# A change to a kernel

A Trainium2 kernel in raw Bass. Each change is traced through the code before it is run; then its result is given, and at the end why.

## The inputs

From the reference program:

~~~python
kernel_name = 'mk_macaron_d1_jaxref_r8_90a7e0'
_drawn_inputs = setup_inputs
def setup_inputs(seed: int=0):
    np.random.seed(seed)
    _w = jnp.asarray
    def _L0_attn_setup():
        import jax, jax.numpy as jnp
        import numpy as np
        N_HEAD = 16
        EPS = 1e-05
        ROPE_BASE = 10000.0
        key = jax.random.key(seed)
        ks = jax.random.split(key, 6)
        B, T, C = (2, 256, 128)
        s = 0.02
        return {'x': jax.random.normal(ks[0], (B, T, C), dtype=jnp.float32), 'wq': jax.random.normal(ks[1], (C, C), dtype=jnp.float32) * s, 'wk': jax.random.normal(ks[2], (C, C), dtype=jnp.float32) * s, 'wv': jax.random.normal(ks[3], (C, C), dtype=jnp.float32) * s, 'wproj': jax.random.normal(ks[4], (C, C), dtype=jnp.float32) * s, 'g_rms': jnp.ones((C // N_HEAD,), dtype=jnp.float32)}
    _L0_attn_in = _L0_attn_setup()
    def _L0_ffn_setup():
        import jax, jax.numpy as jnp
        import numpy as np
        D_MODEL, D_FF, N_EXP = (128, 512, 8)
        key = jax.random.key(seed)
        ks = jax.random.split(key, 8)
        s = lambda fan_in: 1.0 / np.sqrt(fan_in)
        x = jax.random.normal(ks[0], (4, 256, D_MODEL), dtype=jnp.float32)
        Wr = jax.random.uniform(ks[1], (N_EXP, D_MODEL), jnp.float32, -s(D_MODEL), s(D_MODEL))
        br = jax.random.uniform(ks[2], (N_EXP,), jnp.float32, -s(D_MODEL), s(D_MODEL))
        W1 = jax.random.uniform(ks[3], (N_EXP, D_FF, D_MODEL), jnp.float32, -s(D_MODEL), s(D_MODEL))
        b1 = jax.random.uniform(ks[4], (N_EXP, D_FF), jnp.float32, -s(D_MODEL), s(D_MODEL))
        W2 = jax.random.uniform(ks[5], (N_EXP, D_MODEL, D_FF), jnp.float32, -s(D_FF), s(D_FF))
        b2 = jax.random.uniform(ks[6], (N_EXP, D_MODEL), jnp.float32, -s(D_FF), s(D_FF))
        return {'x': x, 'Wr': Wr, 'br': br, 'W1': W1, 'b1': b1, 'W2': W2, 'b2': b2}
    _L0_ffn_in = _L0_ffn_setup()
    _d = {'L0_attn_x': _L0_attn_in['x'], 'L0_attn_wq': _L0_attn_in['wq'], 'L0_attn_wk': _L0_attn_in['wk'], 'L0_attn_wv': _L0_attn_in['wv'], 'L0_attn_wproj': _L0_attn_in['wproj'], 'L0_attn_g_rms': _L0_attn_in['g_rms'], 'L0_ffn_Wr': _L0_ffn_in['Wr'], 'L0_ffn_br': _L0_ffn_in['br'], 'L0_ffn_W1': _L0_ffn_in['W1'], 'L0_ffn_b1': _L0_ffn_in['b1'], 'L0_ffn_W2': _L0_ffn_in['W2'], 'L0_ffn_b2': _L0_ffn_in['b2']}
    _x0 = _d['L0_attn_x']
    _d['L0_attn_x'] = jax.random.normal(jax.random.fold_in(jax.random.key(seed), 1), (16, 256, 128), dtype=_x0.dtype)
    del _x0
    return _d
def setup_inputs(seed=0):
    import zlib
    import numpy as np
    out = dict(_drawn_inputs(seed))
    spreads = {'L0_attn_g_rms': (1.0, 0.6)}
    factors = {'L0_attn_wq': 6.196, 'L0_attn_wk': 8.0, 'L0_attn_wv': 5.443, 'L0_attn_wproj': 5.307}
    for name, (base, spread) in spreads.items():
        noise = np.random.default_rng([zlib.crc32(name.encode()), seed]).standard_normal(out[name].shape)
        drawn = base * np.exp(spread * noise) if base else spread * noise
        out[name] = jnp.asarray(drawn.astype(out[name].dtype))
    for name, factor in factors.items():
        out[name] = (out[name] * factor).astype(out[name].dtype)
    return out
~~~

## The kernel

This version passes the check below. Parts that the changes do not touch are left out, as marked.

~~~python
import concourse.bass as bass
from concourse import mybir
from contextlib import ExitStack
import numpy as np
P = 128
SEQ_TILES = 2
N_SEQ = 16
N_TILES = N_SEQ * SEQ_TILES
T = SEQ_TILES * P
N_HEAD = 16
HD = P // N_HEAD
N_EXP = 8
# ... lines 13 to 15 left out
S_TILES = N_TILES + N_EXP - 1
# ... lines 17 to 21 left out
R_XS = 15
FIRST_XS = 7
R_WS = 3
R_YS = 6
# ... lines 26 to 29 left out
MAX_LEAD = 6
# ... lines 31 to 55 left out
ROW = P + 3
ROW_STEP = P + 16
CAP = N_TILES * P + P
R_X2 = 15
ROUTE_LOTS = ((0, 12), (12, 20), (20, 26), (26, 32))
LAST_LOT = len(ROUTE_LOTS) - 1
POOL_NORM_AT = {32: 0, 45: 1}
POOL_LOGITS_AT = {35: 0, 48: 1}
# ... lines 64 to 72 stand in the diff
STORE_AT.update({n: (2 * n - 98, 2 * n - 97) for n in range(55, 59)})
STORE_AT.update({n: (2 * n - 100, 2 * n - 99) for n in range(60, 63)})
TABLE_AT = 60
FULL = ROUTE_LOTS[LAST_LOT - 1][1] - N_EXP + 1
# ... lines 77 to 82 stand in the diff
LAST = {"norm": 3, "inverse": 5, "logits": 5, "hot": 6, "seen": 7, "rank": 9, "place": 8,
        "ends": 9, "gaps": 10, "experts": 11, "offsets": 12}
XN_AT = {-20: 0, -16: 1, -10: 2, -8: 3, -2: 4}
GATHER_STEP = [0, 1, 2, 3, 4, 5, 6, 9, 10, 13, 14, 17, 18, 21, 22, 25]
def program(nc, x, wqkvT, wpT, g_rms, wrT, br, w1T, b1, w2T, b2,
            ident, before, ones, expert_rank, tile_start, rope_cos, rope_sin, out):
# ... lines 89 to 92 left out
    slots = nc.dram_tensor("slots", [N_EXP * CAP + P, ROW], F32).ap()
# ... lines 94 to 99 left out
    with ctx:
# ... lines 101 to 104 left out
        def sem(name):
            return ctx.enter_context(nc.semaphore(name))
# ... lines 107 to 109 left out
        Sent = sb("Sent", [P, ROW])
# ... lines 111 to 122 left out
        I = sb("I", [P, P])
# ... lines 124 to 187 left out
        Xs2 = AtCol[:].rearrange("p b d i -> p (b d i)").bitcast(F32)[:, 0:R_X2 * ROW].rearrange("p (u r) -> p u r", r=ROW)
        Xr = sb("Xr", [P, 2, P])
        Pt = sb("Pt", [P, 2, GH, SEQ_TILES, T])
        Xs = Pt[:].rearrange("p u h c t -> p (u h c t)")[:, 0:R_XS * ROW].rearrange("p (u x) -> p u x", x=ROW)
# ... lines 192 to 197 left out
        Ys = sb("Ys", [P, R_YS, P])
# ... lines 199 to 207 left out
        Zero = sb("Zero", [P, HD])
# ... lines 209 to 219 left out
        PS = pb("PS", [P, 8, 512])
# ... lines 221 to 228 left out
        lgT_ps = sem("lgT_ps")
# ... lines 230 to 248 left out
        x2_in = [sem(f"x2_in{u}") for u in range(R_X2)]
# ... lines 250 to 264 left out
        at_tile = sem("at_tile")
        ids_ready = sem("ids_ready")
        tok_ps = sem("tok_ps")
        tok_ready = sem("tok_ready")
        rows_out = sem("rows_out")
        b1_ps = sem("b1_ps")
# ... lines 271 to 277 stand in the diff
        bs_ready = sem("bs_ready")
        xb_ready = sem("xb_ready")
        h_ps = sem("h_ps")
        hA_ready = sem("hA_ready")
        hB_ready = sem("hB_ready")
        y_ps = sem("y_ps")
# ... lines 284 to 290 stand in the diff
        xn_seq = sem("xn_seq")
        filled6 = sem("filled6")
        emptied6 = sem("emptied6")
        filled7 = sem("filled7")
        emptied7 = sem("emptied7")
        qkT_ps = sem("qkT_ps")
# ... lines 297 to 310 left out
        exp_ready = sem("exp_ready")
        rden_ready = sem("rden_ready")
        const_done = sem("const_done")
        block = ctx.enter_context(nc.Block())
        N_ALL = N_SEQ * N_GRP
        N_CONST = 20
# ... lines 317 to 324 left out
        for j in range(GROUPS[1], N_TILES):
            GATHER_AT.setdefault(GATHER_STEP[j - GROUPS[1]], []).append(j)
# ... lines 327 to 331 left out
        HIGH, LOW = ((0, slice(0, 3, 2)), (1, slice(0, 2))), ((0, 1), (1, 2))
        def group(m):
            return 0 <= m < N_ALL
        def seq(n, lead):
            b, r = divmod(n + lead, N_GRP)
            return b if r == 0 and 0 <= b < N_SEQ else -1
# ... lines 338 to 344 stand in the diff
        where, used = {}, {6: 0, 7: 0}
        def use(bank, *key):
            used[bank] += 1
            where[key] = bank, used[bank]
        def late(n):
            return 0 <= n and group(n + QKT_LEAD)
        for n in range(FIRST, END):
            swap = late(n) and n % 2 == 0
            if group(n - 1) and n % 2 == 0:
# ... lines 354 to 359 left out
            if group(n + QKT_LEAD) and n < 0:
# ... lines 361 to 381 left out
        def norm_seq(n, ahead=0):
            b = [b for b in range(N_SEQ) if n == N_GRP * b - (11 if b < 3 else 10) - ahead]
            return b[0] if b else -1
        def rank_bank(i):
            return bank_of("rank", i)
        def xt_bank(n):
            return n % 2 if n < SINGLE else 0
        def y_bank(n):
            return 6 + n % 2 if n < SINGLE else 1
        def tile_expert(k, t):
# ... lines 392 to 397 stand in the diff
            return TAIL_TILE <= n < S_TILES
        def count(first, n, u):
            return len([t for t in range(first, n + 1) if t % R_YS == u])
        @block.sync
        def _(sp):
            for dst, src in ((I, ident), (Wr, wrT)):
                sp.dma_start(dst[:], src).then_inc(turn_in, 16)
            for c in range(N_CHUNK):
                a, b = c * CH, (c + 1) * CH
                sp.dma_start(X[:, a:b, :], x_tiles[:, a:b, :]).then_inc(x_in[c], 16)
            for dst, src in ((Before, before), (Br, br.partition_broadcast(P)),
                             (Rank, expert_rank), (Start, tile_start.rearrange("a t -> (a t)").partition_broadcast(P))):
                sp.dma_start(dst[:], src).then_inc(route_in, 16)
            sp.dma_start(B1rows[:], b1.rearrange("(r p) -> r p", p=P)).then_inc(b1_in, 16)
            sp.dma_start(B2row, b2.unsqueeze(0)).then_inc(b2_in, 16)
            half = N_EXP * D_FF // 2
            sp.dma_start(W1[:, 0:half], w1T[:, 0:half]).then_inc(w1_in, 16)
            sp.wait_ge(const_done, N_CONST)
            sp.wait_ge(ln_shift, 1)
            for c in range(N_CHUNK):
                a, b = c * CH, (c + 1) * CH
                sp.dma_start(row_tiles[:, a:b, :], XX[:, a:b, :]).then_inc(rows_out, 16)
            sp.dma_start(W1[:, half:], w1T[:, half:]).then_inc(w1_in, 16)
            for a in (0, half):
                sp.dma_start(W2[:, a:a + half], w2T[:, a:a + half]).then_inc(w2_in, 16)
            def maxima_rows(b):
                sp.wait_ge(*emptied("nmaxT", b))
                for g in range(N_GRP):
                    sp.dma_start(QkT[SPLIT:P:32, (N_GRP * b + g) % R_QK, 0, :].bitcast(F32),
                                 NmaxT[g:P:32, b % 2, :].bitcast(F32)).then_inc(max_in[(N_GRP * b + g) % R_QK], 16)
            def late_loads():
                for dst, src in ((G8, g_rms.partition_broadcast(P)), (Cos, rope_cos), (Sin, rope_sin)):
                    sp.dma_start(dst[:], src).then_inc(rope_in, 16)
                sp.dma_start(Wqkv[:, 0:2 * P], wqkvT[:, 0:2 * P]).then_inc(rope_in, 16)
                sp.dma_start(Wqkv[:, 2 * P + N_EXP:3 * P + N_EXP], wqkvT[:, 2 * P:3 * P]).then_inc(rope_in, 16)
                for g in range(N_GRP):
                    for h in range(GH):
                        at = 2 * GH * HD * (g // 2) + 2 * HD * h + HD * (g % 2)
                        sp.dma_start(Wp[at:at + HD, 0:P], wpT[HD * (GH * g + h):HD * (GH * g + h + 1), :]).then_inc(wp_in, 16)
                sp.dma_start(slots[N_EXP * CAP:N_EXP * CAP + P, :], Sent[:]).then_inc(sent_out, 16)
            for s in range(S_TILES):
                sp.wait_ge(y_ready, s + 1)
                into = mid_first if s < SINGLE else mid_second if s < SECOND else mid
                sp.dma_start(into[s * P:(s + 1) * P, :], Ys[:, s % R_YS, :]).then_inc(y_kept[s % R_YS], 16)
                if s in COPY_TILE:
                    tiles, whole, more = ((SINGLE, mid_first, mid_second), (SECOND, mid_second, mid))[COPY_TILE[s]]
                    for u in range(R_YS):
                        sp.wait_ge(y_kept[u], 16 * count(0, tiles - 1, u))
                    if COPY_TILE[s]:
                        sp.wait_ge(copied, 16)
                    sp.dma_start(more[0:tiles * P, :], whole).then_inc(copied, 16)
                if s == NMAX_TILE:
                    maxima_rows(0)
                if s == LATE_LOADS:
                    late_loads()
# ... lines 453 to 461 stand in the diff
            def fetch_rows(t, first):
                sp.dma_start(Xs2[:, t % R_X2, :], slots[ds(first, P), :]).then_inc(x2_in[t % R_X2], 16)
            sp.wait_ge(offs_ready, 1)
            firsts = [first_row(t) for t in range(FIRST_ROWS)]
            for i in range(LAST_LOT):
                sp.wait_ge(lot_out[i], 16 * (ROUTE_LOTS[i][1] - ROUTE_LOTS[i][0]))
# ... lines 468 to 471 left out
            sp.wait_ge(sent_ready, 1)
            for e in range(N_EXP):
                first = sp.value_load(SentI[0:1, e:e + 1], min_val=0, max_val=N_EXP * CAP - P)
                sp.dma_start(slots[ds(first, P), :], Sent[:]).then_inc(sent_out, 16)
            sp.wait_ge(offs_ready, 2)
            sp.wait_ge(sent_out, 16 * (N_EXP + 1))
# ... lines 478 to 485 stand in the diff
            nc.gpsimd.iota(Tile[:], [[1, S_TILES], [0, 2]], channel_multiplier=0, allow_small_or_imprecise_dtypes=True).then_inc(const_done, 1)
            nc.gpsimd.memset(XX[:, :, ROW:ROW_STEP], 0.0).then_inc(const_done, 1)
            nc.gpsimd.iota(FromEnd[:], [[P, N_TILES]], base=-N_TILES * P, channel_multiplier=0, allow_small_or_imprecise_dtypes=True).then_inc(const_done, 1)
            nc.gpsimd.iota(Row[:], [[0, 1]], channel_multiplier=1, allow_small_or_imprecise_dtypes=True).then_inc(const_done, 1)
            nc.gpsimd.memset(Smax[:], 0.0).then_inc(const_done, 1)
            nc.gpsimd.memset(HL[:, :, :, :, :, 3, :].rearrange("p u q t h d -> p (u q t h) d").bitcast(F32), 0.0).then_inc(const_done, 1)
            nc.gpsimd.memset(Vg[:], 0.0).then_inc(const_done, 1)
            nc.gpsimd.iota(Region[:], [[CAP, N_EXP]], channel_multiplier=0, allow_small_or_imprecise_dtypes=True).then_inc(const_done, 1)
            nc.gpsimd.iota(Id[:], [[P, N_TILES]], channel_multiplier=1).then_inc(const_done, 1)
            nc.gpsimd.memset(Sent[:], 0.0).then_inc(const_done, 1)
            pool.wait_ge(const_done, 11)
            nc.gpsimd.iota(Sent[:, P + 2:P + 3].bitcast(I32), [[0, 1]], base=N_TILES * P, channel_multiplier=0).then_inc(const_done, 1)
            nc.gpsimd.memset(Vg[:].rearrange("p u t k c -> p (u t k) c")[:, :, 0:GH * 32]
                             .rearrange("p n (h r) -> p n h r", r=32)[:, :, :, HD:HD + 1], 1.0).then_inc(const_done, 1)
            nc.gpsimd.memset(Zero[:], 0.0).then_inc(const_done, 1)
            nc.gpsimd.memset(HL[:, :, 1, :, :, 3, 0:1].rearrange("p u t h d -> p u (t h) d").bitcast(F32), 1.0).then_inc(const_done, 1)
            nc.gpsimd.memset(Ones[:], 1.0).then_inc(const_done, 1)
            nc.gpsimd.memset(Ranks32[:, 0, :], float(N_TILES)).then_inc(const_done, 1)
            nc.gpsimd.memset(Ranks32[:, 1, :], 0.0).then_inc(const_done, 1)
            nc.gpsimd.memset(Fresh[:], 1.0).then_inc(const_done, 1)
            pool.wait_ge(const_done, N_CONST - 1)
            nc.gpsimd.memset(Fresh[:, :, 0:1], 0.0).then_inc(const_done, 1)
            pool.wait_ge(const_done, N_CONST)
# ... lines 509 to 512 left out
            pool.wait_ge(after_ready, 1)
            nc.gpsimd.tensor_tensor(After, NotBefore, I[:], ALU.subtract).then_inc(after_ready, 1)
            def gather(t):
                u = t % R_XS
                if t >= R_XS:
                    pool.wait_ge(y_ready, t - R_XS + 1)
# ... lines 519 to 525 stand in the diff
            def place(i, j):
                if j == ROUTE_LOTS[i][0]:
                    pool.wait_ge(lot_ready, i + 1)
                pool.indirect_dma_start(
                    slots, bass.IndirectOffsetOnAxis(ap=SlotI[:, j:j + 1], axis=0),
                    XX[:, j, 0:ROW], None,
                    bounds_check=N_EXP * CAP - 1, oob_is_err=False).then_inc(lot_out[i], 16)
            def scatter(t):
                n = S_TILES + t
# ... lines 535 to 542 stand in the diff
                    X[:, j, :], None, whole,
                    bass.IndirectOffsetOnAxis(ap=SlotI[:, j:j + 1], axis=0),
                    bounds_check=tiles * P - 1, oob_is_err=False).then_inc(mid_in[lot(j)], 16)
            pool_norms = list(range(POOL_LOTS, N_LOT + 1)) + [N_LOT + 1 + i for i in (*POOL_NORM_AT.values(), LAST_LOT)]
            pool_logits = [*POOL_LOGITS_AT.values(), LAST_LOT]
            def lot_layernorm(i):
# ... lines 549 to 566 left out
            def rope(b, tt):
# ... lines 568 to 574 left out
                nc.gpsimd.tensor_tensor(Rot[:, u, :, tt, :].rearrange("p q (h d) -> p q h d", d=HD), heads,
                                        RopeA[:, tt].unsqueeze(2).to_broadcast([P, 2, N_HEAD, HD]), ALU.mult)
                half = HD // 2
                swapped = RotB[:, :, tt, :].rearrange("p q (h d) -> p q h d", d=HD)
                for a, c in ((0, half), (half, 0)):
                    last = nc.gpsimd.tensor_tensor(swapped[:, :, :, a:a + half], heads[:, :, :, c:c + half],
                                                   RopeB[:, tt, :, a:a + half].unsqueeze(2).to_broadcast([P, 2, N_HEAD, half]),
                                                   ALU.mult)
                last.then_inc(rot_terms, 1)
                if tt == 1:
                    j = SEQ_TILES * b
                    pool.wait_ge(std_ready, lot(j))
                    nc.gpsimd.tensor_tensor(Lg[:, j:j + SEQ_TILES, :], QkRaw[:, u, :, 2 * P:2 * P + N_EXP],
                                            Std[:, j:j + SEQ_TILES].unsqueeze(2).to_broadcast([P, SEQ_TILES, N_EXP]),
# ... lines 589 to 591 left out
            def split(b):
# ... lines 593 to 598 left out
                if b >= len(HIGH_TILE):
                    for qk, slots in HIGH:
                        hl = HL[:, u, qk].rearrange("p t h s d -> p (t h) s d")
                        last = nc.gpsimd.tensor_tensor(hl[:, :, slots, :],
                                                       Rn[:, u, n * qk:n * qk + n].unsqueeze(2).to_broadcast([P, n, 2, HD]),
                                                       Zero[:].unsqueeze(1).unsqueeze(1).to_broadcast([P, n, 2, HD]), ALU.add)
# ... lines 605 to 611 left out
            def lot_logits(i):
                r = slice(*ROUTE_LOTS[i])
                shape = [P, r.stop - r.start, N_EXP]
                pool.wait_ge(ln_rstd, N_LOT + 2 + i)
                nc.gpsimd.tensor_tensor(NegMr[:, r], Mean[:, r], Rstd[:, r], ALU.mult).then_inc(lg_terms, 1)
                pool.wait_ge(*emptied("proj", r.stop // SEQ_TILES - 1))
                nc.gpsimd.tensor_tensor(Lg[:, r], Lg[:, r], Rstd[:, r].unsqueeze(2).to_broadcast(shape), ALU.mult).then_inc(lg_terms, 1)
                pool.wait_ge(lg_terms, 2 * pool_logits.index(i) + 2)
                nc.gpsimd.tensor_scalar(NegMr[:, r], NegMr[:, r], -1.0, None, ALU.mult).then_inc(ln_shift, 1)
                nc.gpsimd.tensor_tensor(Lg[:, r], Lg[:, r], Br[:].unsqueeze(1).to_broadcast(shape), ALU.add).then_inc(lg_ready, 1)
            def step(n):
                if n in DRAIN_AT:
                    nc.gpsimd.drain()
                for k, j in enumerate(STORE_AT.get(n, ())):
                    pool.wait_ge(exp_ready, 2 * n + k)
# ... lines 627 to 632 stand in the diff
                    split(norm_seq(n))
                if seq(n, 14) >= 0:
                    rope(seq(n, 14), 1)
                for j in GATHER_AT.get(n, ()):
# ... lines 637 to 646 stand in the diff
            for t in range(FIRST_XS):
                gather(t)
            ahead = list(range(FIRST_XS, S_TILES))
            for t in range(S_TILES):
                pool.wait_ge(y_ready, t + 1)
                for _ in range(GATHERS.get(t, 1)):
                    if ahead:
                        gather(ahead.pop(0))
                for j in EARLY_LOADS.get(t, ()):
# ... lines 656 to 661 left out
                    fetch(j)
                for n in RAMP_POOL.get(t, ()):
                    step(n)
            stored(S_TILES)
            pool.wait_ge(copied, 16 * 2)
            for n in range(RAMP_END, END):
# ... lines 668 to 682 stand in the diff
                pe.wait_ge(x_in[c], 16)
                if c >= len(TURN_BANKS):
                    pe.wait_ge(xnT_ready, c - len(TURN_BANKS) + 1)
                for u in range(CH):
                    last = nc.tensor.transpose(PS[:, TURN_BANKS[c % len(TURN_BANKS)], u * P:(u + 1) * P], X[:, CH * c + u, :], I[:])
                last.then_inc(xnT_ps, 1)
            def logits(r):
# ... lines 690 to 693 left out
                last.then_inc(lgT_ps, 1)
# ... lines 695 to 729 left out
            def experts(k):
# ... lines 731 to 752 left out
                def down(t):
# ... lines 754 to 759 left out
                    if n >= SINGLE:
                        pe.wait_ge(y_ready, n)
                    elif n >= 2:
                        pe.wait_ge(y_ready, n - 1)
                    for c in range(FC):
                        last = nc.tensor.matmul(PS[:, y_bank(n), 0:P], HsT[:, n % 2, c, :],
# ... lines 766 to 769 left out
                for t in range(S_TILES + 1):
                    if k:
                        for n in DRAIN_FIRST.get(t, ()):
                            step(n)
                        if t == LAST["rank"]:
# ... lines 775 to 781 left out
                    if k:
                        for n in DRAIN_SECOND.get(t, ()):
# ... lines 784 to 788 left out
                    if not k:
# ... lines 790 to 793 left out
                        for n in RAMP_PE.get(t, ()):
                            step(n)
            def fill_const(count):
                for _ in range(count):
                    nc.tensor.matmul(PS[:, 7, :], Col[:, :, 0], Col[:].rearrange("p c i -> p (c i)").unsqueeze(1).to_broadcast([P, 2, 2 * P]),
# ... lines 799 to 820 left out
            def max_scores(m, pair):
# ... lines 822 to 828 left out
                if pair == 1 and group(m - MAX_LEAD):
                    pe.wait_ge(exp_ready, 2 * (m - MAX_LEAD) + 1)
# ... lines 831 to 844 left out
            def scores(m):
                b, g = divmod(m, N_GRP)
                pe.wait_ge(max_in[m % R_QK], 16 * (m // R_QK + 1))
                pe.wait_ge(smax_ready, min(2 * (m + MAX_LEAD - 1) + (1 if m else 2), 2 * N_ALL))
                if m:
                    pe.wait_ge(exp_ready, 2 * m - 2)
                    pe.wait_ge(qkT_ready, min(m, N_ALL - QKT_LEAD))
                def products(heads):
                    for c in range(SEQ_TILES):
                        for h in heads:
                            rows = slice(32 * h, 32 * h + SPLIT + 1)
                            last = nc.tensor.matmul(PS[:, score_bank(m, h // 2) + h % 2, c * T:(c + 1) * T],
                                                    QkT[rows, m % R_QK, 1, c * P:(c + 1) * P],
                                                    QkT[rows, m % R_QK, 0, :], start=True, stop=True)
# ... lines 859 to 866 stand in the diff
                        pe.wait_ge(exp_ready, 2 * m)
                    products(range(GH)).then_inc(score_ps, 2)
            def values(m):
                b, g = divmod(m, N_GRP)
                if m == N_ALL - 1:
                        pe.wait_ge(exp_ready, 2 * m + 2)
# ... lines 873 to 908 left out
            def wp_turn():
                pe.wait_ge(wp_in, 16 * N_HEAD)
                pe.wait_ge(y_ready, SINGLE)
# ... lines 912 to 930 left out
            def step(n):
                if group(n):
# ... lines 933 to 935 left out
                if n == 0:
                    pe.wait_ge(y_ready, S_TILES)
                if group(n + MAX_LEAD) and n >= 0:
                    max_scores(n + MAX_LEAD, 0)
                if n < 0 or not group(n + QKT_LEAD):
                    small(n)
                if group(n - 1):
                    values(n - 1)
                if group(n + QKT_LEAD) and n < 0:
                    qk_transpose(n + QKT_LEAD)
                if group(n + MAX_LEAD):
                    max_scores(n + MAX_LEAD, 1)
                if group(n + QKT_LEAD) and n >= 0:
# ... lines 949 to 955 left out
            pe.wait_ge(const_done, 1)
# ... lines 957 to 988 left out
        def _(act):
            def copy(dst, src):
                return nc.scalar.activation(dst, src, ACT.Copy)
# ... lines 992 to 999 left out
            def chunk_copy(c):
                act.wait_ge(xnT_ps, c + 1)
                copy(XT[:, c, :], PS[:, TURN_BANKS[c % len(TURN_BANKS)], :]).then_inc(xnT_ready, 1)
            def logits_copy(r):
                act.wait_ge(lgT_ps, r + 1)
                copy(LgT[:, r, :], PS[:, LGT_BANKS[r], :]).then_inc(lgT_ready, 1)
            def ids():
                act.wait_ge(at_tile, 1)
                act.wait_ge(const_done, N_CONST)
                nc.scalar.activation(Ids[:, :, 1, :, :], AtTile[:], ACT.Copy, scale=Row[:, 0:1]).then_inc(ids_ready, 1)
            def experts(k):
                K0 = k * S_TILES
                def x_evacuate(t):
# ... lines 1013 to 1016 left out
                    copy(XsT[:, n % 2, :], PS[:, xt_bank(n), 0:P]).then_inc(xsT_ready, 1)
# ... lines 1018 to 1027 left out
                def w_copy(t):
# ... lines 1029 to 1032 left out
                    copy(Ws[:, n % R_WS, :], W1[:, ds(e * D_FF, D_FF)]).then_inc(ws_ready, 1)
# ... lines 1034 to 1038 left out
                def run():
                    x_evacuate(0)
                    for t in range(S_TILES):
                        if k:
                            for n in DRAIN_FIRST.get(t, ()):
                                step(n)
                            if t == LAST["inverse"]:
# ... lines 1046 to 1053 left out
                        if k:
                            for n in DRAIN_SECOND.get(t, ()):
                                step(n)
                        else:
                            if t == WP_TURN:
                                act.wait_ge(wpT_ps, 1)
                                copy(WpT[:], PS[:, 7, 0:P]).then_inc(wpT_ready, 1)
                            if t in INVERSE_TILE:
                                inverse_deviation(INVERSE_TILE[t])
                            for n in RAMP_ACT.get(t, ()):
# ... lines 1064 to 1067 left out
            def exps(m, pair):
                act.wait_ge(score_ps, 2 * m + pair + 1)
                if pair == 0 and m == 0:
                    act.wait_ge(y_ready, S_TILES)
                nc.scalar.activation(Pt[:, m % 2, 2 * pair:2 * pair + 2, :, :].rearrange("p h c t -> p (h c t)"),
                                     PS[:, score_bank(m, pair):score_bank(m, pair) + 2, :].rearrange("p h t -> p (h t)"),
                                     ACT.Exp, bias=1.0).then_inc(exp_ready, 1)
            def yu_copy(j):
# ... lines 1076 to 1079 left out
                copy(YuT[:, j % N_GRP, :], PS[:, 6, 0:T]).then_inc(emptied6, 1)
# ... lines 1081 to 1085 left out
            def turn_copy(n):
                b, c = seq(n, -7), seq(n, 17)
                act.wait_ge(*filled("turn", n))
                if b >= 0:
                    last = copy(YnT[:], PS[:, 7, 0:T])
                if c >= 0:
                    if c >= 2:
                        act.wait_ge(*filled("qkv1", c - 2))
                    last = copy(XnT[:, c % 2, 0:T], PS[:, 7, T:2 * T])
# ... lines 1095 to 1101 left out
            def qkv_copy(b, tt):
# ... lines 1103 to 1106 left out
                copy(QkRaw[:, b % 2, tt, :], PS[:, bank_of(f"qkv{tt}", b), 0:2 * P + N_EXP])
                copy(Vg[:, b % R_V, tt, :, 0:GH * 32].rearrange("p k (h r) -> p k h r", r=32)[:, :, :, 0:HD],
                     PS[:, bank_of(f"qkv{tt}", b), 2 * P + N_EXP:3 * P + N_EXP].rearrange("p (k h d) -> p k h d", k=N_GRP, d=HD)).then_inc(emptied(f"qkv{tt}", b)[0], 1)
            def qkT_copy(m):
# ... lines 1111 to 1113 left out
                copy(QkT[:, m % R_QK].rearrange("p q t -> p (q t)"), PS[:, qkT_bank(m), :]).then_inc(qkT_copied(m)[0], 1)
# ... lines 1115 to 1137 left out
            def high(b):
                u, n = b % 2, SEQ_TILES * N_HEAD
                act.wait_ge(rn_ready, b + 1)
                for qk, slots in HIGH:
                    hl = HL[:, u, qk].rearrange("p t h s d -> p (t h) s d")
                    last = copy(hl[:, :, slots, :], Rn[:, u, n * qk:n * qk + n].unsqueeze(2).to_broadcast([P, n, 2, HD]))
                last.then_inc(hi_ready, 1)
            def step(n):
                if group(n):
# ... lines 1147 to 1153 left out
                if group(n):
                    exps(n, 1)
                if group(n - 1) and n % 2 == 0:
                    yu_copy(n // 2 - 1)
                if group(n + QKT_LEAD):
# ... lines 1159 to 1165 left out
                if norm_seq(n, 1) >= 0:
                    inverse_root(norm_seq(n, 1))
# ... lines 1168 to 1178 left out
                chunk_copy(c)
            logits_copy(1)
            inverse_deviation(0)
            act.wait_ge(b1_ps, 1)
            copy(B1T[:], PS[:, 4, 0:N_EXP * FC]).then_inc(b1_ready, 1)
            for i, bank in enumerate(B2_BANKS):
# ... lines 1185 to 1190 stand in the diff
            run()
            begin, run = experts(1)
            for n in range(RAMP_END, TAIL):
                step(n)
                if n == TAIL - 2:
                    begin()
            run()
        @block.vector
        def _(dve):
# ... lines 1200 to 1233 left out
            def scaled_logits(r, logits):
                shape = [P, r.stop - r.start, N_EXP]
                link(tt_(Lg[:, r], logits, Rstd[:, r].unsqueeze(2).to_broadcast(shape), ALU.mult))
                link(tt_(Lg[:, r], Lg[:, r], Br[:].unsqueeze(1).to_broadcast(shape), ALU.add))
            def one_hot(r):
                shape = [P, r.stop - r.start, N_EXP]
                over_experts = lambda a: a.unsqueeze(2).to_broadcast(shape)
                ranks = Rank[:].unsqueeze(1).to_broadcast(shape)
# ... lines 1242 to 1244 left out
            def pick(r):
                shape = [P, r.stop - r.start, N_EXP]
                over_experts = lambda a: a.unsqueeze(2).to_broadcast(shape)
                ranks = Rank[:].unsqueeze(1).to_broadcast(shape)
# ... lines 1249 to 1254 left out
            def slot_numbers(r, groups=()):
                shape = [P, r.stop - r.start, N_EXP]
                if groups:
                    a, b, c = groups
                    for k, (lo, hi) in enumerate(((0, a), (a, b), (b, c))):
                        last = tt_(Place[:, lo:hi], Seen[:, lo:hi], Bases[:, k].unsqueeze(1).to_broadcast([P, hi - lo, N_EXP]), ALU.add)
                    link(last)
                    past, far = [P, c - a, N_EXP], [P, c - b, N_EXP]
                    tt_(Lg[:, a:c], Place[:, a:c], Ends[:, 0].unsqueeze(1).to_broadcast(past), ALU.is_ge)
                    link(tt_(Far, Place[:, b:c], Limit[:].unsqueeze(1).to_broadcast(far), ALU.is_ge))
                    tt_(Lg[:, a:c], Lg[:, a:c], Jump[:, 0].unsqueeze(1).to_broadcast(past), ALU.mult)
                    link(tt_(Far, Far, Jump[:, 1].unsqueeze(1).to_broadcast(far), ALU.mult))
                    link(tt_(Place[:, a:c], Place[:, a:c], Lg[:, a:c], ALU.add))
                    link(tt_(Place[:, b:c], Place[:, b:c], Far, ALU.add))
                else:
                    link(tt_(Place[:, r], Seen[:, r], Base[:].unsqueeze(1).to_broadcast(shape), ALU.add))
# ... lines 1271 to 1280 left out
            def tile_experts(a, b, into):
                shape = [P, b - a, N_EXP]
                link(tt_(ExpC[:, a:b], End[:].unsqueeze(1).to_broadcast(shape),
                         Start[:, 0:b - a].unsqueeze(2).to_broadcast(shape), ALU.is_le))
                link(nc.vector.tensor_reduce(ExpF[:, a:b], ExpC[:, a:b], AX, ALU.add))
                return ts_(into[:, a:b], ExpF[:, a:b], float(N_EXP - 1), None, ALU.min)
            def tile_offsets(a, b):
                shape = [P, b - a, N_EXP]
                link(tt_(ExpC[:, a:b], ExpC[:, a:b], Gap[:].unsqueeze(1).to_broadcast(shape), ALU.mult))
                link(nc.vector.tensor_reduce(OffF[:, a:b], ExpC[:, a:b], AX, ALU.add))
                link(tt_(OffF[:, a:b], OffF[:, a:b], Start[:, 0:b - a], ALU.add))
            def lot_logits(i):
                r = slice(*ROUTE_LOTS[i])
                row_shift(i + 1)
                dve.wait_ge(*emptied("proj", r.stop // SEQ_TILES - 1))
                scaled_logits(r, Lg[:, r])
# ... lines 1297 to 1342 left out
            def route():
                every = slice(0, N_TILES)
                for r in range(2):
                    half = slice(r * N_TILES // 2, (r + 1) * N_TILES // 2)
                    dve.wait_ge(logits_ps, r + 1)
                    last = tt_(Lg[:, half].rearrange("p (i u) e -> p u i e", u=CH),
                               PS[:, LG_BANKS[r], :].rearrange("p (u i x) -> p u i x", u=CH, i=CH)[:, :, :, 0:N_EXP],
                               Rstd[:, half].rearrange("p (i u) -> p u i", u=CH).unsqueeze(3).to_broadcast([P, CH, CH, N_EXP]),
# ... lines 1351 to 1353 left out
                link(tt_(Lg[:], Lg[:], Br[:].unsqueeze(1).to_broadcast([P, N_TILES, N_EXP]), ALU.add))
                one_hot(every)
                pick(every)
                dve.wait_ge(const_done, N_CONST)
# ... lines 1358 to 1372 left out
                tt_(Bases[:], PS[:, 3, 3 * N_EXP:6 * N_EXP].rearrange("p (k e) -> p k e", e=N_EXP),
                    Base[:].unsqueeze(1).to_broadcast([P, 3, N_EXP]), ALU.add)
# ... lines 1375 to 1379 left out
                dve.wait_ge(const_done, N_CONST)
                link(nc.vector.tensor_copy(DivF[:], Div[:]))
                def pairs(v):
                    return v.rearrange("p (b i) -> p b i", i=2).unsqueeze(2)
                wide = [P, N_PAIR, S_TILES, 2]
                tt_(AtTile[:], Tile[:].unsqueeze(1).to_broadcast(wide), pairs(DivF[:]).to_broadcast(wide), ALU.is_equal).then_inc(at_tile, 1)
                dve.wait_ge(at_tile, 1)
                tt_(Ids[:, :, 0, :, :], AtTile[:], pairs(FromEnd[:]).to_broadcast(wide), ALU.mult).then_inc(ids_ready, 1)
                half = [P, COL_TILES // 2, P, 2]
                for b in (slice(c, c + COL_TILES // 2) for c in range(0, N_PAIR, COL_TILES // 2)):
                    tt_(AtCol[:, b], Col[:].unsqueeze(1).to_broadcast(half),
                        pairs(ModF[:])[:, b].to_broadcast(half), ALU.is_equal).then_inc(at_col, 1)
# ... lines 1392 to 1396 left out
                link(tt_(ExpC2, Ends[:].rearrange("p k e -> p (k e)").unsqueeze(1).to_broadcast(wide),
                         Start[:].unsqueeze(2).to_broadcast(wide), ALU.is_le))
                link(nc.vector.tensor_reduce(ExpF[:], ExpC2, AX, ALU.add))
                link(nc.vector.tensor_copy(ExpI[:], ExpF[:]))
                ts_(ExpI[:], ExpI[:], N_EXP - 1, None, ALU.bitwise_and).then_inc(slots_ready, 1)
                dve.wait_ge(slots_ready, 1)
                dve.wait_ge(b1_ready, 1)
                dve.wait_ge(b2_ready, 1)
            def experts(k):
# ... lines 1406 to 1412 stand in the diff
                    ts_(Xr[:, n % 2, :], xs[:, u, 0:P], xs[:, u, P:P + 1], xs[:, u, P + 1:P + 2],
                        ALU.mult, ALU.add).then_inc(xr_ready, 1)
                def load(t):
                    n = K0 + t
                    e = dve.value_load(tile_expert(k, t), min_val=0, max_val=N_EXP - 1)
                    if n >= 2:
# ... lines 1419 to 1421 left out
                    xs = Xs2[:, t % R_X2, 0:P] if k else Xs[:, t % R_XS, 0:P]
                    tt_(xs, xs, B2[:, ds(e * P, P)], ALU.add).then_inc(xb_ready, 1)
# ... lines 1424 to 1428 left out
                        dve.wait_ge(y_ps, n - 1)
                    for c in range(2, FC):
                        last = ts_(HsT[:, n % 2, c, :], PS[:, h_bank(n) + 1, (c - 2) * P:(c - 1) * P],
                                   Bs[:, n % 2, c:c + 1], 0.0, ALU.add, ALU.max)
                    last.then_inc(hB_ready, 1)
                def output(t):
# ... lines 1435 to 1447 stand in the diff
                load(0)
                for t in range(S_TILES + 1):
                    if not k and tail(t):
                        maxima(t - TAIL_TILE, 0)
                    elif t < S_TILES:
# ... lines 1453 to 1461 left out
                    if k:
                        for n in DRAIN_FIRST.get(t, ()) + DRAIN_SECOND.get(t, ()):
                            step(n)
                        last_lot(t)
                    else:
# ... lines 1467 to 1474 left out
                        for n in RAMP_DVE.get(t, ()):
# ... lines 1476 to 1481 left out
            def rope_tables():
                half = HD // 2
                dve.wait_ge(rope_in, 16 * 5)
                for qk in range(2):
                    scale = HD ** -0.5 if qk == 0 else 1.0
                    for a, c in ((0, half), (half, 0)):
                        wide = [P, SEQ_TILES, half]
                        g_same = G8[:, a:a + half].unsqueeze(1).to_broadcast(wide)
                        g_swap = G8[:, c:c + half].unsqueeze(1).to_broadcast(wide)
# ... lines 1491 to 1513 left out
            def normalise(b):
                u = b % 2
                dve.wait_ge(rr_ready, b + 1)
                dve.wait_ge(rot_ready, SEQ_TILES * (b + 1))
                if b >= 2:
                    dve.wait_ge(hl_ready, b - 1)
                n = SEQ_TILES * 2 * N_HEAD
                tt_(Rn[:, u], Rot[:, u].rearrange("p q t (h d) -> p (q t h) d", d=HD),
                    Rr[:, u].unsqueeze(2).to_broadcast([P, n, HD]), ALU.mult).then_inc(rn_ready, 1)
# ... lines 1523 to 1538 left out
            def y_normalise(b):
# ... lines 1540 to 1545 left out
                tt_(Yn[:].rearrange("p t (n j d) -> p (t n) j d", j=2, d=HD), yb[:, :, :, 0:HD],
                    Rden[:].unsqueeze(3).to_broadcast([P, SEQ_TILES * N_HEAD // 2, 2, HD]), ALU.mult)\
                    .then_inc(emptied7, 1)
            def residual(b):
                dve.wait_ge(*filled("proj", b))
                xs = X[:, SEQ_TILES * b:SEQ_TILES * (b + 1), :]
# ... lines 1552 to 1554 left out
                tt_(xs, ps[:, :, 0:P], xs, ALU.add)
# ... lines 1556 to 1566 left out
            def step(n):
                if n in RANK_AT:
                    lot_take(RANK_AT[n])
                if group(n + MAX_LEAD) and n >= 0:
                    maxima(n + MAX_LEAD, 0)
# ... lines 1572 to 1575 left out
                if group(n + MAX_LEAD):
                    maxima(n + MAX_LEAD, 1)
# ... lines 1578 to 1581 left out
                    xn(seq(n, 20))
                if late(n):
                    small_take(n)
                if n in STATS_AT:
                    reload(STATS_AT[n])
                    if STATS_AT[n] < POOL_LOTS:
# ... lines 1588 to 1595 stand in the diff
                    layernorm(N_LOT + 1 + NORM_AT[n])
                if n in LOGITS_AT:
                    lot_logits(LOGITS_AT[n])
                if n in HOT_AT:
                    if HOT_AT[n] < len(POOL_LOGITS_AT):
                        dve.wait_ge(lg_ready, HOT_AT[n] + 1)
                    one_hot(slice(*ROUTE_LOTS[HOT_AT[n]]))
                if n in PICK_AT:
# ... lines 1604 to 1609 stand in the diff
                i = len(ROUTE_LOTS) - 1
                r = slice(*ROUTE_LOTS[i])
                if t == LAST["hot"]:
                    dve.wait_ge(lg_ready, len(POOL_LOGITS_AT) + 1)
                    one_hot(r)
                if t == LAST["seen"]:
                    pick(r)
                    lot_seen(i)
                if t == LAST["place"]:
                    lot_take(i)
                    lot_place(i)
                if t == LAST["ends"]:
                    rest_ends()
                if t == LAST["gaps"]:
                    rest_gaps()
                if t == LAST["experts"]:
                    rest_experts()
                if t == LAST["offsets"]:
# ... lines 1628 to 1685 left out
~~~

## The check

Each version is built for the chip and then run in the instruction-level simulator with its race detector on. The run must end, and the outputs must be finite and agree with the reference within bounds. A version can fail by a data race, a semaphore race, a deadlock, NaN or inf, wrong values, a read of memory that it has not written, or a refusal by the build. The simulator fills memory that was never written with NaN and refuses most reads of bytes that still belong to an earlier tile.

## Change 1, to the kernel above

~~~diff
--- before.py
+++ after.py
@@ -64,9 +64,9 @@
 NORM_AT = {56: 2}
 INVERSE_AT = {34: 0, 47: 1, 57: 2}
 LOGITS_AT = {57: 2}
-HOT_AT = {38: 0, 50: 1, 57: 2}
+HOT_AT = {37: 0, 49: 1, 57: 2}
 PICK_AT = {38: 0, 50: 1, 57: 2}
-SEEN_AT = {39: 0, 51: 1, 57: 2}
+SEEN_AT = {38: 0, 50: 1, 57: 2}
 RANK_AT = {41: 0, 53: 1, 59: 2}
 PLACE_AT = {42: 0, 54: 1, 59: 2}
 STORE_AT = {n: (n - 43,) for n in range(43, 55)}
@@ -77,6 +77,8 @@
 TAIL = 65
 FIRST_ROWS = 3
 DRAIN_AT = (43, 55)
+LAST_STORES = {9: 1, 10: 1, 11: 1, 12: 1, 13: 1, 14: 1}
+CATCH_UP = (17, 20, 23, 26, 29, 32)
 LATE_LOADS = 3
 DRAIN_FIRST = {1: (65,)}
 DRAIN_SECOND = {2: (66, 67), 3: (68,)}
@@ -271,7 +273,7 @@
         b1_ready = sem("b1_ready")
         b2_ps = sem("b2_ps")
         b2_ready = sem("b2_ready")
-        xs_in = [sem(f"xs_in{u}") for u in range(R_XS)]
+        ring_moved = [sem(f"ring_moved{u}") for u in range(R_XS)]
         ws_ready = sem("ws_ready")
         xsT_ps = sem("xsT_ps")
         xsT_ready = sem("xsT_ready")
@@ -284,7 +286,6 @@
         y_ready = sem("y_ready")
         copied = sem("copied")
         y_kept = [sem(f"y_kept{u}") for u in range(R_YS)]
-        y_out = [sem(f"y_out{u}") for u in range(R_YS)]
         mid_in = [None] + [sem(f"mid_in{i}") for i in range(1, N_LOT + 1)]
         lot_stats = sem("lot_stats")
         lot_terms = sem("lot_terms")
@@ -338,7 +339,7 @@
         def score_bank(m, pair):
             return 4 if pair else 0 if m % 2 else 2
         def in_pairs(m):
-            return m % 2 == 1 or not group(m + MAX_LEAD)
+            return not group(m + MAX_LEAD)
         def max_bank(m, pair):
             return 2 if m < MAX_LEAD else 2 * ((m + pair) % 2)
         FILLED, EMPTIED = {6: filled6, 7: filled7}, {6: emptied6, 7: emptied7}
@@ -392,6 +393,8 @@
             return (Exp2I if k and t >= FULL else ExpI)[0:1, t:t + 1]
         def h_bank(n):
             return 4 if tail(n) else 2 + 2 * (n % 2)
+        def scattered(t):
+            return 16 * (len(range(t % R_X2, S_TILES, R_XS)) + t // R_X2 + 1)
         def relus(n):
             return n - min(max(n - TAIL_TILE, 0), S_TILES - TAIL_TILE)
         def tail(n):
@@ -453,9 +456,8 @@
             for b in range(1, N_SEQ):
                 maxima_rows(b)
             def fetch_tile(t):
-                n = S_TILES + t
                 if t >= R_X2:
-                    sp.wait_ge(y_out[(n - R_X2) % R_YS], 16 * count(S_TILES, n - R_X2, (n - R_X2) % R_YS))
+                    sp.wait_ge(ring_moved[t % R_X2], scattered(t - R_X2))
                 fetch_rows(t, first_row(t))
             def first_row(t):
                 return sp.value_load(OffI[0:1, t:t + 1], min_val=0, max_val=N_EXP * CAP)
@@ -478,8 +480,8 @@
             sp.wait_ge(lot_out[LAST_LOT], 16 * (ROUTE_LOTS[LAST_LOT][1] - ROUTE_LOTS[LAST_LOT][0]))
             for t in range(FULL, S_TILES):
                 fetch_tile(t)
-            for u in range(R_YS):
-                sp.wait_ge(y_out[u], 16 * count(S_TILES, 2 * S_TILES - 1, u))
+            for t in range(S_TILES - R_X2, S_TILES):
+                sp.wait_ge(ring_moved[t % R_X2], scattered(t))
         @block.gpsimd
         def _(pool):
             nc.gpsimd.iota(Col[:], [[1, P], [0, 2]], channel_multiplier=0, allow_small_or_imprecise_dtypes=True).then_inc(const_done, 1)
@@ -519,7 +521,7 @@
                 pool.indirect_dma_start(
                     Xs[:, u, 0:P + 2], None, rows,
                     bass.IndirectOffsetOnAxis(ap=TokI[:, t:t + 1], axis=0),
-                    bounds_check=N_TILES * P - 1, oob_is_err=False).then_inc(xs_in[u], 16)
+                    bounds_check=N_TILES * P - 1, oob_is_err=False).then_inc(ring_moved[u], 16)
             def stored(tiles):
                 for u in range(R_YS):
                     pool.wait_ge(y_kept[u], 16 * count(0, tiles - 1, u))
@@ -535,8 +537,8 @@
                 pool.wait_ge(y_ready, n + 1)
                 pool.indirect_dma_start(
                     out, bass.IndirectOffsetOnAxis(ap=Xs2[:, t % R_X2, P + 2:P + 3].bitcast(I32), axis=0),
-                    Ys[:, n % R_YS, :], None,
-                    bounds_check=N_TILES * P - 1, oob_is_err=False).then_inc(y_out[n % R_YS], 16)
+                    Xs2[:, t % R_X2, 0:P], None,
+                    bounds_check=N_TILES * P - 1, oob_is_err=False).then_inc(ring_moved[t % R_X2], 16)
             def fetch(j):
                 whole, tiles = (mid_first, SINGLE) if j < GROUPS[0] else (mid_second, SECOND) if j < GROUPS[1] else (mid, S_TILES)
                 pool.indirect_dma_start(
@@ -627,6 +629,8 @@
                     place([i for i, (a, b) in enumerate(ROUTE_LOTS) if a <= j < b][0], j)
                 if STATS_AT.get(n - 1, 0) >= POOL_LOTS:
                     lot_layernorm(STATS_AT[n - 1])
+                if n in POOL_LOGITS_AT:
+                    lot_logits(POOL_LOGITS_AT[n])
                 if seq(n, 16) >= 0:
                     rope(seq(n, 16), 0)
                 if norm_seq(n) > 0:
@@ -637,10 +641,6 @@
                     fetch(j)
                 if n in POOL_NORM_AT:
                     lot_layernorm(N_LOT + 1 + POOL_NORM_AT[n])
-                if n in POOL_LOGITS_AT:
-                    lot_logits(POOL_LOGITS_AT[n])
-            pool.wait_ge(lgT_ps, 2)
-            nc.gpsimd.memset(Xs, 0.0).then_inc(const_done, 1)
             pool.wait_ge(const_done, N_CONST + 1)
             pool.wait_ge(rows_out, 16 * N_CHUNK)
             pool.wait_ge(tok_ready, 1)
@@ -668,15 +668,18 @@
                 step(n)
             nc.gpsimd.drain()
             last = list(range(*ROUTE_LOTS[LAST_LOT]))
+            owed = []
             for t in range(S_TILES):
-                for _ in range(2):
-                    if t > LAST["place"] and last:
-                        place(LAST_LOT, last.pop(0))
                 if t == LAST["norm"]:
                     lot_layernorm(N_LOT + 1 + LAST_LOT)
                 if t == LAST["logits"]:
                     lot_logits(LAST_LOT)
-                scatter(t)
+                owed.append(t)
+                pool.wait_ge(y_ready, S_TILES + t + 1)
+                for _ in range(LAST_STORES.get(t, 0)):
+                    place(LAST_LOT, last.pop(0))
+                for _ in range(0 if t in LAST_STORES else 2 if t in CATCH_UP else 1):
+                    scatter(owed.pop(0))
         @block.tensor
         def _(pe):
             def turn_chunk(c):
@@ -859,8 +862,7 @@
                     return last
                 if in_pairs(m):
                     products((0, 1)).then_inc(score_ps, 1)
-                    if m:
-                        pe.wait_ge(exp_ready, 2 * m)
+                    pe.wait_ge(exp_ready, 2 * m)
                     products((2, 3)).then_inc(score_ps, 1)
                 else:
                     if m:
@@ -1185,6 +1187,8 @@
                 act.wait_ge(b2_ps, i + 1)
                 last = nc.scalar.activation(B2[:, i * D_FF:(i + 1) * D_FF], PS[:, bank, :], ACT.Copy, scale=0.5)
             last.then_inc(b2_ready, 1)
+            act.wait_ge(const_done, N_CONST)
+            copy(Xs, Zero[:, 0:1].unsqueeze(1).to_broadcast([P, R_XS, ROW])).then_inc(const_done, 1)
             ids()
             begin, run = experts(0)
             begin()
@@ -1406,7 +1410,7 @@
                 K0 = k * S_TILES
                 def scale(t):
                     n = K0 + t
-                    u, ring, sems, xs = (t % R_X2, R_X2, x2_in, Xs2) if k else (t % R_XS, R_XS, xs_in, Xs)
+                    u, ring, sems, xs = (t % R_X2, R_X2, x2_in, Xs2) if k else (t % R_XS, R_XS, ring_moved, Xs)
                     dve.wait_ge(sems[u], 16 * (t // ring + 1))
                     if n >= 2:
                         dve.wait_ge(xsT_ps, n - 1)
@@ -1435,13 +1439,10 @@
                     n = K0 + t
                     dve.wait_ge(y_ps, n + 1)
                     dve.wait_ge(xb_ready, n + 1)
-                    if n >= R_YS:
-                        if n - R_YS < S_TILES:
-                            dve.wait_ge(y_kept[n % R_YS], 16 * count(0, n - R_YS, n % R_YS))
-                        else:
-                            dve.wait_ge(y_out[n % R_YS], 16 * count(S_TILES, n - R_YS, n % R_YS))
+                    if not k and n >= R_YS:
+                        dve.wait_ge(y_kept[n % R_YS], 16 * count(0, n - R_YS, n % R_YS))
                     xs = Xs2[:, t % R_X2, 0:P] if k else Xs[:, t % R_XS, 0:P]
-                    nc.vector.scalar_tensor_tensor(out=Ys[:, n % R_YS, :], in0=PS[:, y_bank(n), 0:P], scalar=0.5, in1=xs,
+                    nc.vector.scalar_tensor_tensor(out=xs if k else Ys[:, n % R_YS, :], in0=PS[:, y_bank(n), 0:P], scalar=0.5, in1=xs,
                                                    op0=ALU.mult, op1=ALU.add).then_inc(y_ready, 1)
                 scale(0)
                 scale(1)
@@ -1588,8 +1589,6 @@
                         layernorm(STATS_AT[n])
                 if seq(n, 13) >= 0:
                     sums(seq(n, 13))
-                if norm_seq(n) >= 0:
-                    normalise(norm_seq(n))
                 if n in PLACE_AT:
                     lot_place(PLACE_AT[n])
                 if n in NORM_AT:
@@ -1604,6 +1603,8 @@
                     pick(slice(*ROUTE_LOTS[PICK_AT[n]]))
                 if n in SEEN_AT:
                     lot_seen(SEEN_AT[n])
+                if norm_seq(n) >= 0:
+                    normalise(norm_seq(n))
                 if n == TABLE_AT:
                     full_table()
             def last_lot(t):
~~~

### Trace

1. Hunks in order:
 - HOT_AT 38→37 and 50→49; SEEN_AT 39→38 and 51→50.
 - LAST_STORES and CATCH_UP are new tables.
 - xs_in becomes ring_moved (15 semaphores); y_out is gone.
 - in_pairs drops odd m.
 - scattered(t) is new.
 - SP: fetch_tile and the final waits use ring_moved.
 - Pool: gather increments ring_moved; scatter's source is Xs2 and it increments ring_moved; lot_logits moves earlier in the step; the memset of Xs and `wait_ge(lgT_ps, 2)` go; the last loop delays scatters with `owed`.
 - PE: `if m` drops in the paired branch.
 - ACT: zeroes Xs by a copy.
 - DVE: scale waits on ring_moved; output writes in place for k=1; normalise moves to after SEEN.

2. Numbers: S_TILES = 32+8-1 = 39, both rings are 15, FULL = 26-8+1 = 19, N_ALL = 64, groups per sequence 4. Lot 3 covers tiles 26..31, so there are six places.

3. Timetable on DVE. `one_hot` at step 37 waits `lg_ready` 1, which Pool raises at its step 35; at 49 it waits for Pool step 48. Can Pool 35 depend on DVE 37? lot_logits(0) waits `ln_rstd` (table entry 34) and proj of sequence 5, which the norm of lot 0 at Pool step 32 already follows. At 48 Pool first runs `place` with `exp_ready` 96, met by exps(47,1). Neither reaches forward to DVE 37 or 49 in the printed lines. Pick and seen in one step, in the order HOT, PICK, SEEN, also occur at 57. One_hot and pick in separate calls also occur in last_lot at t=6 and 7. The bodies are left out, so any scratch they share with step code cannot be read here; the printed arguments are slices of r.

4. Semaphore ring_moved. Is any count ambiguous? Slot 0 gets gathers of tiles 0, 15, 30: 48. scattered(0) = 16*(3+1) = 64; scattered(30) = 16*(3+3) = 96. Slot 9 gets tiles 9, 24: scattered(9) = 16*(2+1) = 48, scattered(24) = 64. The first scatter is issued after `y_ready` 40, and DVE has by then waited each gather in `dve.wait_ge(sems[u], 16 * (t // ring + 1))`. So every gather increment precedes every scatter increment. Scatter 15 reads a slot filled by fetch 15, which waited scattered(0); two scatters of one slot are therefore never in flight together. Each target has one way to be met.

5. Final waits: t = 24..38 cover residues 9..14 and 0..8, each at that slot's last total. All output writes are covered.

6. in_pairs. For odd m<58, the else branch waits `exp_ready` 2m and writes all heads. Take m=7: pair 0 is banks 0 and 1, pair 1 banks 4 and 5. Value 14 means exps(6,1) has read banks 4 and 5. Banks 0 and 1 were used by max_scores(12,0): max_bank = 2*(12%2) = 0. The wait `smax_ready` 2*(7+5)+1 = 25 says maxima(12,0) is finished. max_scores(13,1) goes to bank 2*(14%2) = 0 and waits `exp_ready` 2*7+1, so exps(7,0) has read first. No bank collision appears.

7. Can the earlier wait hang? exps(m-1,1) stands before exps(m,0) on ACT and needs only score_ps 2m. The old branch made the same wait inside the same scores(m), between the products. No printed wait before exps(m-1,1) needs products of m. score_ps rises by 2, and exps waits 2m+1 and 2m+2. In the paired branch m is at least 58, so `if m` never mattered.

8. Pool lot_logits move. At 35: 35+16=51 and 35+14=49 are not multiples of 4, and 4b-10=35 has no b. At 48: 48+16=64 gives b=16, out of range; 62 and 58 are not multiples of 4. No rope or split is crossed, and POOL_NORM_AT holds 32 and 45. The order is the same in effect.

9. Zeroing Xs on ACT. Xs lies over Pt, and the old `lgT_ps` 2 wait protected earlier readers. ACT runs logits_copy(1), which waits `lgT_ps` 2, before this copy. Zero is written by Pool within the first 20 increments: 11, then Sent, Vg, Zero, HL, Ones, two Ranks32, two Fresh = 20, so `wait_ge(const_done, N_CONST)` covers it. ACT makes the 21st, only after 20, and Pool's `wait_ge(const_done, N_CONST + 1)` holds the gathers. The input is [P,1] broadcast to [P,15,131], equal to Xs; `high` broadcasts ACT inputs likewise, and ScalarE reads and writes SBUF. The b2_ps wait ahead of it preceded ids() already, and Pool waits tok_ready anyway. What else lies over Pt is left out.

10. Output in place. For k=1, `out=xs` with `in1=xs` is elementwise over one address; in0 is PSUM, so only one input is PSUM and one SBUF. The xb_ready wait covers the B2 addition. Columns 0:128 are written; the row number in column 130 stays, and scatter reads it. scale's read of the same slot is a DVE instruction ahead of the B2 addition, so the xb_ready wait covers it too, and Xr, not Xs2, goes on. Scatter waits `y_ready` n+1. Refill of the slot waits ring_moved at the full total; the Trainium skill's DMA page says the full increment means the transfer has landed, so the read has ended. For Ys, dropping the y_out wait is sound, since Ys has no k=1 writer or reader.

11. Pool's last loop by hand. t=0..8: one scatter each. t=9..14: six places, none scattered, six owed. t=15,16: scatters 9,10; t=17: 11,12; t=20: 15,16. Extra ones at 17, 20, 23, 26, 29, 32 total six: 9+24+6 = 39 scatters, so the list ends empty and pop never fails.

12. Hang through the delay? Tiles up to 18 are fetched after scatters 0..3. Tile 19 needs lot_out[3], so Pool t=14 and y of tile 14. DVE runs that near iteration 15 with scale about two ahead, tile 17, inside 18. The exact scale call is left out, though 18 leaves one spare. lot_ready 4 comes from lot_place at DVE t=8, before y of tile 9. Tile 24 waits scatter 9, issued at y of tile 15; tile 26 waits scatter 11, at y 17; a lag of at most six stays below 15. The waits are satisfiable.

13. normalise after place: at step 42 it is b=13 after lot_place(0), at 38 b=12 after pick and seen. The work now ahead waits on nothing printed that needs rn_ready 13 or 14. Pool's split(12) at its step 38 follows, while lot_logits at 35 precedes it.

14. Weighing: every printed count and order closes. The riskiest new access is the refill of an Xs2 slot that a delayed scatter still reads, closed by `sp.wait_ge(ring_moved[t % R_X2], scattered(t - R_X2))`. What remains is the hidden scratch of one_hot and what lies over Pt. The forecast is a pass.

Verdict before the run: it passes the check (chance of passing: 83 in 100).

### Result

The version passed the check. It also gave the right result on a Trainium2 chip.

## Why change 1 passed

A near version failed with a semaphore race:

~~~text
SemaphoreRace: Pool (I-1952) increments semaphore 212:y_out3 from 16 to 32 and is not ordered after SP (I-493)'s wait for it >= 16, which can be met by Pool (I-1903) (incremented it to 16) and also by this update: on hardware the wait may pass after either.
~~~

From that version to this one (the hunks that bear on the fault; 3 others are left out):

~~~diff
--- before.py
+++ after.py
@@ -395,4 +394,6 @@
         def h_bank(n):
             return 4 if tail(n) else 2 + 2 * (n % 2)
+        def scattered(t):
+            return 16 * (len(range(t % R_X2, S_TILES, R_XS)) + t // R_X2 + 1)
         def relus(n):
             return n - min(max(n - TAIL_TILE, 0), S_TILES - TAIL_TILE)
@@ -456,7 +457,6 @@
                 maxima_rows(b)
             def fetch_tile(t):
-                n = S_TILES + t
                 if t >= R_X2:
-                    sp.wait_ge(y_out[(n - R_X2) % R_YS], 16 * count(S_TILES, n - R_X2, (n - R_X2) % R_YS))
+                    sp.wait_ge(ring_moved[t % R_X2], scattered(t - R_X2))
                 fetch_rows(t, first_row(t))
             def first_row(t):
@@ -522,5 +522,5 @@
                     Xs[:, u, 0:P + 2], None, rows,
                     bass.IndirectOffsetOnAxis(ap=TokI[:, t:t + 1], axis=0),
-                    bounds_check=N_TILES * P - 1, oob_is_err=False).then_inc(xs_in[u], 16)
+                    bounds_check=N_TILES * P - 1, oob_is_err=False).then_inc(ring_moved[u], 16)
             def stored(tiles):
                 for u in range(R_YS):
@@ -539,5 +539,5 @@
                     out, bass.IndirectOffsetOnAxis(ap=Xs2[:, t % R_X2, P + 2:P + 3].bitcast(I32), axis=0),
                     Xs2[:, t % R_X2, 0:P], None,
-                    bounds_check=N_TILES * P - 1, oob_is_err=False).then_inc(y_out[n % R_YS], 16)
+                    bounds_check=N_TILES * P - 1, oob_is_err=False).then_inc(ring_moved[t % R_X2], 16)
             def fetch(j):
                 whole, tiles = (mid_first, SINGLE) if j < GROUPS[0] else (mid_second, SECOND) if j < GROUPS[1] else (mid, S_TILES)
@@ -1411,5 +1411,5 @@
                 def scale(t):
                     n = K0 + t
-                    u, ring, sems, xs = (t % R_X2, R_X2, x2_in, Xs2) if k else (t % R_XS, R_XS, xs_in, Xs)
+                    u, ring, sems, xs = (t % R_X2, R_X2, x2_in, Xs2) if k else (t % R_XS, R_XS, ring_moved, Xs)
                     dve.wait_ge(sems[u], 16 * (t // ring + 1))
                     if n >= 2:
~~~

The count most easily broken is the one that frees an `Xs2` slot. Scatters now read `Xs2` in place and DVE no longer waits for a scatter before it writes an output of k = 1.

In the near version scatter t raised `y_out[n % R_YS]`, n = 39 + t. Tiles 0 and 6 both raise `y_out3`, to 16 and 32. SP's wait for 16 likely belongs to the fetch of tile 15 (n − 15 = 39). Nothing made scatter 6 follow scatter 0's completion or SP's wait, so either could meet it, as the message says. In the kernel before change 1 `output` of n = 45 first waited `y_out3` >= 16, and scatter 6 waits for that output.

Here the scatter raises `ring_moved[t % R_X2]`. The next scatter of slot 0 is tile 15, and fetch 15 waits `scattered(0)` = 64 first. Scatter 15 follows through `x2_in`, `scale` and `y_ready`. Gather 15 likewise waits `y_ready` 1, after `scale` took gather 0.

The deciding rule is the message's; the Trainium skill's DMA page gives the chip's reason: two DMAs in flight on one semaphore can fill its count together.

The trace in hindsight. Step 4 decided it, with the slot 0 totals 48, 64 and 96 and "two scatters of one slot are therefore never in flight together"; step 10 covered the refill. Step 4 left out why two gathers of one slot stay apart: gather t + 15 waits `y_ready` t + 1. Step 13 left out sequence 15, normalised at step 50. Steps 3, 9 and 12 rested partly on left-out bodies: the scratch of `one_hot`, what lies over `Pt`, the place of the `scale` call and of `lot_ready`. The simulator's pass settles those doubts for the printed schedule there, and the reported right result on Trainium2 shows one good chip outcome.

To carry over. When a change moves a DMA's source to another ring or drops a wait that spaced the DMAs, check, for every semaphore they raise, that each increment a wait does not count is ordered after that wait or after the increments it counts; giving the semaphore the new ring's period is one way.
